# A change to a kernel

A Trainium2 kernel in raw Bass. Each change is traced through the code before it is run; then its result is given, and at the end why.

## The inputs

From the reference program:

~~~python
kernel_name = 'mk_flamingo_gated_d2_seqx_r8_e60e9b'
~~~

The reference program's inputs, by name, type and shape:

~~~text
x: float32 [16, 56, 128]
ctx_1024: float32 [16, 1500, 128]
mask_1x1xSxS2_ik0: int32 [1, 1, 56, 1500]
g_xattn: float32 [2]
g_ffn: float32 [2]
L0_xattn_Wq: float32 [128, 1024]
L0_xattn_bq: float32 [1024]
L0_xattn_Wk: float32 [128, 1024]
L0_xattn_bk: float32 [1024]
L0_xattn_Wv: float32 [128, 1024]
L0_xattn_bv: float32 [1024]
L0_xattn_Wo: float32 [1024, 128]
L0_xattn_bo: float32 [128]
L0_ffn_Wg: float32 [128, 8]
L0_ffn_W1: float32 [8, 128, 512]
L0_ffn_b1: float32 [8, 512]
L0_ffn_W2: float32 [8, 512, 128]
L0_ffn_b2: float32 [8, 128]
L1_xattn_w_q: float32 [128, 128]
L1_xattn_w_k: float32 [128, 128]
L1_xattn_w_v: float32 [128, 128]
L1_xattn_w_o: float32 [128, 128]
L1_ffn_Wr: float32 [8, 128]
L1_ffn_W1: float32 [8, 512, 128]
L1_ffn_W2: float32 [8, 128, 256]
~~~

## The kernel

This version passes the check below. Parts that the changes do not touch are left out, as marked.

~~~python
import concourse.bass as bass
from concourse import mybir
from contextlib import ExitStack
F32 = mybir.dt.float32
BF16 = mybir.dt.bfloat16
I32 = mybir.dt.int32
ALU = mybir.AluOpType
ACT = mybir.ActivationFunctionType
AX = mybir.AxisListType.X
P = 128
NB, NQ, C = 16, 56, 128
NK = 1500
KC, KP = 12, 125
H = 16
TOK = NB * NQ
HALF = TOK // 2
TILES = H * NQ // P
STEPS = NB * TILES
PAIR = 2 * TILES
BANKK = 500
DH0, DH1 = 64, 8
E = 8
FF0, FF1 = 512, 256
TOPK = TOK * 2 // E
EPS = 1e-5
T1 = H // 2
R1 = 2 * NQ
STEPS1 = NB * T1
W1T = 2 * DH1
VW = W1T + 1
KS_ROWS = 107
SHIFT_ROW = 96
KS_LOADS = 16 * 3 * T1
STACK = (0, 32, 64)
FIRST_ITEM = (0, 2, 4, 6, 7)
SECOND_ITEM = {0: 1, 1: 3, 2: 5, 4: 8}
MASK_ROWS = ((16, 0, 16), (48, 16, 16), (80, 32, 16), (99, 48, 8))
MASKED = -float(2 ** 100)
SHIFTS = [27, 23, 19, 15, 11, 7, 3, 0]
def least(eng, sem, value):
    if isinstance(value, int) and value <= 0:
        return
    eng.wait_ge(sem, value)
def apart(eng, done):
    eng.wait_ge(done, 1)
def first_loop_last(eng, count, body):
    body(0)
    with eng.Fori(1, count - 1) as i:
        body(i)
    body(count - 1)
def flamingo(nc, x, ctx_d, mask_d, g_xattn, g_ffn, Wq, bq, Wk, bk, Wv, bv, Wo, bo,
             Wg, W1, b1, W2, b2, w_q, w_k, w_v, w_o, Wr, V1, V2, out):
    stack = ExitStack()
    with stack:
        def sb(name, shape, dt=F32):
            return stack.enter_context(nc.sbuf_tensor(name, shape, dt))
        sems = {}
        def sem(name):
            if name not in sems:
                sems[name] = stack.enter_context(nc.semaphore(name))
            return sems[name]
        xT = sb("xT", [P, TOK])
        xn = sb("xn", [P, TOK])
        sq = sb("sq", [P, TOK])
# ... lines 65 to 80 left out
        tril = sb("tril", [P, E, E])
        rep = sb("repeat_ident", [NQ, HALF], BF16)
        keep = sb("keep", [NQ, 2])
        repk = sb("repeat_keep", [NQ, HALF], BF16)
        ones_q = sb("ones_q", [NQ, P], BF16)
        place_m = sb("place_mask_rows", [NQ, 112], BF16)
        parity_c = sb("parity_columns", [P, 2])
        parity_r = sb("parity_rows", [R1, W1T])
        merge = sb("merge_rows", [R1, NQ])
        tail = sb("tail_rows", [3, NK], BF16)
        mbias = sb("mask_bias", [NQ, NK], BF16)
        stage = sb("stage", [P, 2, FF0])
        wl1 = sb("L1_proj", [P, 4, C])
        wl1T = sb("L1_proj_T", [P, 4, C])
        woT = wl1T[:, 3, :]
        kvs = sb("kv_split", [P, 2, 2, C], BF16)
        bias_c = sb("bias_columns", [P, 64])
        U = sb("U", [P, H])
        qbias = sb("qbias", [P, H])
        prod = sb("bq_bk", [P, H])
        rrow = sq[0:H, :]
        rtile = sb("rtile", [STEPS, P])
        rcol = sb("rcol", [P, STEPS])
        crow = sb("crow", [H, 1])
        mx = sb("mx", [P, 4])
        mh = sb("minus_max_halves", [R1, 2, 2], BF16)
        on1 = sb("outputs_scaled1", [R1, T1 * W1T])
        identb = sb("ident_bf16", [P, P], BF16)
        nb = sb("nb", [P, 2])
        sums = sb("sums", [P, 2, 3])
        den = sb("den", [P, 2])
        gates = sb("gates", [P, 4])
        eps_c = sb("eps", [P, 1])
# ... lines 114 to 129 left out
        cols = sb("cols", [P, 8])
        q32 = qo[:, :, :].rearrange("p a n -> p (a n)").bitcast(F32)
        raw = {}
        at = 0
# ... lines 134 to 149 left out
        ks = qflat[:, 0:2 * T1 * NK].rearrange("p (a j n) -> p a j n", a=2, j=T1)
        kT = qflat[:, 2 * T1 * NK:2 * T1 * NK + 2 * NK].rearrange("p (a n) -> p a n", a=2)
        qs = W12[:, :, :, :].rearrange("p a b n -> p (a b n)")[:, 0:STEPS1 * R1]
        pt1 = pr32[0:KP, 0:2 * KC * R1].rearrange("p (a n) -> p a n", a=2)
        vals = [m[0:KP, :, :].rearrange("p a n -> p (a n)").bitcast(F32)[:, 0:KC * T1 * VW].rearrange(
            "p (c j w) -> p c j w", c=KC, j=T1) for m in (Ms, Ns)]
        wqs = stage[:, :, :].rearrange("p a n -> p (a n)").bitcast(BF16)[:, 0:2 * T1 * 112].rearrange(
            "p (a j m) -> p a j m", a=2, j=T1)
        aT = xn[:, :]
        mask_i = pr32[0:NQ, 0:NK].bitcast(I32)
        r_dram = nc.dram_tensor("r_rows", [NB, H, NQ], F32, kind="Internal").ap()
        ps = stack.enter_context(nc.psum_tensor("ps", [P, 8 * 512], F32))
        def bank(k, n=512, p=P):
            return ps[0:p, k * 512:k * 512 + n]
        block = stack.enter_context(nc.Block())
        def fold_part(dst, a, g):
            v = dst[:, a, :].rearrange("p (a c s n) -> p a c s n", a=2, s=2, n=C)
            return v[:, g % 4 // 2, :, g % 2, :]
        BQ, BK, BV, BO, OB = 0, 8, 16, 24, 25
        def blocks_of(name, n, width=P):
            return [raw[name][:, width * k:width * (k + 1)] for k in range(n)]
# ... lines 171 to 186 left out
        NG = len(groups)
        split_before = [sum(g[4] is not None for g in groups[:k]) for k in range(NG + 1)]
        def context_load(sp, b, parity, want):
            sp.dma_start(cx[:, parity, :], ctx_d[b].rearrange("(p c) d -> p (c d)", c=KC)).then_inc(sem("ld_cx"), 16)
        @block.sync
        def _(sp):
# ... lines 193 to 211 left out
            def pair(i):
                for m in range(2):
                    if not (isinstance(i, int) and i == 0 and m == 0):
                        sp.wait_ge(sem("a0_O"), PAIR * i + TILES * m)
                    context_load(sp, (2 * i + m + 1) % NB if isinstance(i, int) else 2 * i + (m + 1), (m + 1) % 2, 0)
# ... lines 217 to 219 left out
            sp.wait_ge(sem("a0_O"), STEPS)
            sp.dma_start(cx[:, 1, :], ctx_d[1].rearrange("(p c) d -> p (c d)", c=KC)).then_inc(sem("ldc1"), 16)
            sp.wait_ge(sem("x_2"), 2)
            sp.wait_ge(sem("mbias"), 1)
            for a in range(2):
                for r0, q0, nq in MASK_ROWS:
                    sp.dma_start(ks[r0:r0 + nq, a], mbias[q0:q0 + nq, :].unsqueeze(1).broadcast_to([nq, T1, NK])
                                 ).then_inc(sem(f"ks_fixed{a}"), 16)
                sp.dma_start(ks[SHIFT_ROW:SHIFT_ROW + 3, a], tail[:, :].unsqueeze(1).broadcast_to([3, T1, NK])
                             ).then_inc(sem(f"ks_fixed{a}"), 16)
            def stack_keys(parity):
                for r0, part in zip(STACK, (0, 0, 1)):
                    for j in range(T1):
                        sp.dma_start(ks[r0:r0 + W1T, parity, j, :], kT[W1T * j:W1T * (j + 1), part, :]
                                     ).then_inc(sem(f"ks{parity}"), 16)
            sp.wait_ge(sem("k0_lo"), 3)
            stack_keys(0)
            def pair1(i):
                for m in range(2):
                    b = 2 * i + m
                    if not (isinstance(i, int) and b >= NB - 2):
                        least(sp, sem("p_lo"), 6 * b - 3)
                        sp.dma_start(cx[:, m, :], ctx_d[2 * i + (m + 2)].rearrange("(p c) d -> p (c d)", c=KC)
                                     ).then_inc(sem(f"ldc{m}"), 16)
                    if not (isinstance(i, int) and b == NB - 1):
                        sp.wait_ge(sem("p_lo"), 12 * i + (6 * m + 6))
                        stack_keys(1 - m)
            first_loop_last(sp, NB // 2, pair1)
            sp.wait_ge(sem("out_rows"), 2)
            sp.dma_start(out.rearrange("b q c -> (b q) c").rearrange("(t p) c -> p t c", p=P),
                         xn[:, :].rearrange("p (t c) -> p t c", c=C)).then_inc(sem("stored"), 16)
            sp.wait_ge(sem("stored"), 16)
        @block.gpsimd
        def _(pool):
            chain = [0]
            def link(ins):
                chain[0] += 1
                ins.then_inc(sem("pool_chain"), 1)
                pool.wait_ge(sem("pool_chain"), chain[0])
            def small(dst, src, name="ld_small"):
                pool.dma_start(dst, src).then_inc(sem(name), 16)
# ... lines 261 to 273 left out
            pool.affine_select(out=ident[:, :], in_=ident[:, :], compare_op=ALU.not_equal, fill=1.0, base=0,
                               pattern=[[-1, P]], channel_multiplier=1).then_inc(sem("ident"), 1)
            pool.wait_ge(sem("ident"), 1)
            pool.tensor_copy(identb[:, :], ident[:, :])
            pool.memset(mean_w[:, :], 1.0 / C)
            pool.memset(eps_c[:, :], EPS)
            pool.memset(ones_c[:, :], 1.0)
            link(pool.memset(prod[:, :], 0.0))
            for t in (parity_c, parity_r, ones_q, tail):
                pool.memset(t[:, :], 1.0)
            pool.memset(merge[:, :], 0.0)
            pool.memset(place_m[:, :], 0.0)
            pool.memset(tril[:, :, :], 1.0)
            link(pool.memset(block1[:, :], 1.0))
            link(pool.memset(rep[:, :], 0.0))
            blk = block1[:, :].rearrange("p (b j) -> p b j", j=16)
            link(pool.affine_select(out=blk, in_=blk, compare_op=ALU.is_ge, fill=0.0, base=0,
                                    pattern=[[-16, 8], [0, 16]], channel_multiplier=1))
            link(pool.affine_select(out=blk, in_=blk, compare_op=ALU.is_ge, fill=0.0, base=15,
                                    pattern=[[16, 8], [0, 16]], channel_multiplier=-1))
            for r0 in STACK:
                v = parity_c[r0:r0 + W1T, 0:1]
                link(pool.affine_select(out=v, in_=v, compare_op=ALU.is_ge, fill=0.0, base=DH1 - 1,
                                        pattern=[[0, 1]], channel_multiplier=-1))
                v = parity_c[r0:r0 + W1T, 1:2]
                link(pool.affine_select(out=v, in_=v, compare_op=ALU.is_ge, fill=0.0, base=-DH1,
                                        pattern=[[0, 1]], channel_multiplier=1))
            for s_, v in enumerate((parity_r[:, 0:DH1], parity_r[:, DH1:W1T])):
                link(pool.affine_select(out=v, in_=v, compare_op=ALU.is_ge, fill=0.0, base=-NQ if s_ else NQ - 1,
                                        pattern=[[0, DH1]], channel_multiplier=1 if s_ else -1))
                link(pool.affine_select(out=merge[:, :], in_=merge[:, :], compare_op=ALU.not_equal, fill=1.0, base=-NQ * s_,
                                        pattern=[[-1, NQ]], channel_multiplier=1))
            for r0, q0, nq in MASK_ROWS:
                v = place_m[:, r0:r0 + nq]
                link(pool.affine_select(out=v, in_=v, compare_op=ALU.not_equal, fill=1.0, base=-q0,
                                        pattern=[[-1, nq]], channel_multiplier=1))
            link(pool.affine_select(out=tril[:, :, :], in_=tril[:, :, :], compare_op=ALU.is_ge, fill=0.0, base=-1,
                                    pattern=[[1, E], [-1, E]], channel_multiplier=0))
# ... lines 312 to 316 left out
            pool.memset(valid[:, 0:7], 1.0)
            pool.iota(pj[:, :], pattern=[[0, 16]], base=0, channel_multiplier=1).then_inc(sem("consts"), 1)
            pool.wait_ge(sem("folds0"), 8)
            def split_expert(e):
# ... lines 321 to 327 left out
                for k, ws in enumerate((W1s, W2s)):
                    pool.wait_ge(sem(f"ld_stage{k}"), 16 * (e + 1))
                    pool.tensor_copy(ws[:, 0, bass.ds(e * FF0, FF0)], stage[:, k, :]).then_inc(sem("w_hi"), 1)
                    pool.wait_ge(sem("w_hi"), 2 * e + (k + 1))
                    pool.tensor_tensor(ws[:, 1, bass.ds(e * FF0, FF0)], stage[:, k, :],
                                       ws[:, 0, bass.ds(e * FF0, FF0)], ALU.subtract).then_inc(sem("w_lo"), 1)
            first_loop_last(pool, E, split_expert)
            pool.wait_ge(sem("prep_a"), NG)
# ... lines 336 to 347 left out
                def lows(e):
                    for k in range(units):
                        pool.wait_ge(sem(f"f{L}_hi"), units * e + (k + 1))
                        pool.tensor_tensor(hid_s[:, 1, k % 4, :], hid[:, k % 4, :], hid_s[:, 0, k % 4, :],
                                           ALU.subtract).then_inc(sem(f"f{L}_lo"), 1)
                first_loop_last(pool, E, lows)
        def head_view(a, h, half):
            v = qo[:, a, :].rearrange("c (b h q) -> c b h q", h=H, q=NQ)
            return v[:, 8 * half:8 * half + 8, h, :]
        def three(pe, dst, w, m, start=True, stop=True):
            pe.matmul(dst, w(0), m(0), start=start, stop=False, skip_group_check=True)
            pe.matmul(dst, w(0), m(1), start=False, stop=False, skip_group_check=True)
            return pe.matmul(dst, w(1), m(0), start=False, stop=stop, skip_group_check=True)
        def pe_norm(pe, k):
            for h in range(2):
                if k:
                    pe.wait_ge(sem(f"x_{k}"), h + 1)
                pe.matmul(bank(h, HALF), mean_w[:, :], xT[:, HALF * h:HALF * (h + 1)],
                          start=True, stop=True).then_inc(sem("n_mean"), 1)
            for h in range(2):
                pe.wait_ge(sem("n_sq"), 2 * k + h + 1)
                pe.matmul(bank(2 + h, HALF), mean_w[:, :], sq[:, HALF * h:HALF * (h + 1)],
                          start=True, stop=True).then_inc(sem("n_var"), 1)
        def pe_fold_queries(pe, L):
            pe.wait_ge(sem("n_lo"), 2)
            pe.wait_ge(sem("M0"), 4)
            def two_heads(i):
                for k in range(4):
                    h, half = 2 * i + k // 2, k % 2
                    least(pe, sem(f"q{L}_lo"), 4 * i + (k - 3))
                    three(pe, bank(4 + k, HALF), lambda a: Ms[:, a, bass.ds(h * C, C)],
                          lambda a: xn_s[:, a, HALF * half:HALF * (half + 1)]).then_inc(sem(f"q{L}"), 1)
            first_loop_last(pe, H // 2, two_heads)
        def scores_bank(pe, L, s, n, j):
            parity = (n // TILES) % 2
            for k, (a, b) in enumerate(((0, 0), (0, 1), (1, 0))):
                last = pe.matmul(bank(j, BANKK), qo[:, a, bass.ds(s * P, P)], cT[:, parity, b, BANKK * j:BANKK * (j + 1)],
                                 start=k == 0, stop=k == 2)
            last.then_inc(sem(f"a{L}_S"), 1)
# ... lines 387 to 430 left out
        def pe_attention(pe, L):
            pe.wait_ge(sem(f"q{L}_lo"), 2 * H)
            for j in range(3):
                scores_bank(pe, L, 0, 0, j)
            def pair(i):
                for n in range(PAIR):
                    pe_step(pe, L, i, n)
            first_loop_last(pe, NB // 2, pair)
            pe.wait_ge(sem(f"a{L}_on"), STEPS)
            pe.transpose(bank(6 + (STEPS - 1) % 2)[:, 384:512], o_n[:, (STEPS - 1) % 2, :], ident[:, :]
                         ).then_inc(sem(f"a{L}_OT"), 1)
        def keys_mm(pe, dst, parity, g):
            return three(pe, dst, lambda a: kvs[:, a, 0, :], lambda a: cT[:, parity, a, BANKK * g:BANKK * (g + 1)])
        def values_mm(pe, dst, parity, g):
            for c in range(4):
                k = 4 * g + c
                last = three(pe, dst[0:KP, C * c:C * (c + 1)], lambda a: cT[:, parity, a, KP * k:KP * (k + 1)],
                             lambda a: kvs[:, a, 1, :])
            return last
        def pe_stack_queries(pe):
            pe.wait_ge(sem("n_lo"), 6)
            def two_tiles(i):
                for k in range(4):
                    j, half = 2 * i + k // 2, k % 2
                    least(pe, sem("qs_lo"), 4 * i + (k - 3))
                    dst = bank(4 + k, HALF, KS_ROWS)
                    three(pe, dst, lambda a: wqs[:, a, j, 0:KS_ROWS] if isinstance(j, int) else
                          wqs[:, a].rearrange("p j m -> p (j m)")[:, bass.ds(j * 112, KS_ROWS)],
                          lambda a: xn_s[:, a, HALF * half:HALF * (half + 1)], stop=False)
                    pe.matmul(dst, place_m[:, 0:KS_ROWS], rep[:, :], start=False, stop=True, skip_group_check=True
                              ).then_inc(sem("qs_mm"), 1)
            first_loop_last(pe, T1 // 2, two_tiles)
        def tile_scores(pe, tau, n):
            j, parity = n % T1, n // T1 % 2
            for g in range(3):
                last = pe.matmul(bank(g, BANKK, R1), qs[0:KS_ROWS, bass.ds(tau * R1, R1)],
                                 ks[0:KS_ROWS, parity, j, BANKK * g:BANKK * (g + 1)], start=True, stop=True)
                if g:
                    last.then_inc(sem("b_Sq"), 1)
        def ahead(i, n, d):
            return not (isinstance(i, int) and 2 * T1 * i + n + d >= STEPS1)
        def prepares(i, n):
            return not (isinstance(i, int) and 2 * i + n // T1 == NB - 1)
        def next_item(pe, i, n, k):
            b = 2 * i + n // T1
            par = 1 - n // T1
            if k == 0:
                least(pe, sem("p_hi"), 9 * b)
                pe.wait_ge(sem(f"ldc{par}"), 16 * i + 16)
            elif k <= 6:
                pe.wait_ge(sem("p_lo"), 6 * b + k)
# ... lines 482 to 484 left out
                least(pe, sem("om_done"), b)
# ... lines 486 to 494 left out
        def pe_step1(pe, i, n):
# ... lines 496 to 498 left out
            if ahead(i, n, 2):
                pe.wait_ge(sem("b_m"), tau + 2)
                if j == T1 - 2:
                    pe.wait_ge(sem(f"ks{1 - n // T1}"), KS_LOADS * (i + n // T1) + KS_LOADS)
                tile_scores(pe, tau + 2, (n + 2) % (2 * T1))
            for g in range(3):
                least(pe, sem("b_E"), 3 * tau + (g - 2))
                if g == 0:
                    pe.wait_ge(sem("b_sh"), tau + 1)
                if g == 2 and ahead(i, n, 1):
                    shift(pe, tau + 1, n + 1)
# ... lines 510 to 519 left out
                next_item(pe, i, n, SECOND_ITEM[j])
            if j == 3 and not (isinstance(b, int) and b == 0):
                if prep:
                    pe.wait_ge(sem("p_hi"), 9 * b + 7)
                else:
                    pe.wait_ge(sem("p_hi"), 9 * (NB - 1))
                merge_outputs(pe, b)
        def shift(pe, tau, n):
            pe.wait_ge(sem("b_h"), tau + 1)
            pe.transpose(bank(5)[0:2, 4 * R1:4 * R1 + R1 // 2].bitcast(BF16), mh[:, n % 2, :], identb[0:R1, 0:R1]
                         ).then_inc(sem("b_shT"), 1)
        def outputs(pe, i, n):
            tau = 2 * T1 * i + n
            t = (n - 1) % (2 * T1)
            j, par = t % T1, t // T1
            pe.wait_ge(sem("b_E"), 3 * tau)
            if j == 0:
                least(pe, sem("on_done"), 2 * i + n // T1)
            for k in range(KC):
                last = pe.matmul(bank(6)[0:R1, VW * j:VW * (j + 1)], pt1[:, t % 2, R1 * k:R1 * (k + 1)],
                                 vals[par][:, k, j, :], start=k == 0, stop=k == KC - 1)
            last.then_inc(sem("b_O"), 1)
        def merge_outputs(pe, b):
            pe.wait_ge(sem("on_done"), b)
            pe.matmul(bank(7, NQ), on1[:, :], merge[:, :], start=True, stop=True).then_inc(sem("om_mm"), 1)
        def pe_attention1(pe):
            pe.wait_ge(sem("qs_lo"), 2 * T1)
            pe.wait_ge(sem("v_ones"), 1)
            for a in range(2):
                pe.wait_ge(sem(f"ks_fixed{a}"), 80)
            pe.wait_ge(sem("ks0"), KS_LOADS)
            tile_scores(pe, 0, 0)
            pe.wait_ge(sem("b_m"), 1)
            tile_scores(pe, 1, 1)
            shift(pe, 0, 0)
            def pair(i):
                for n in range(2 * T1):
                    pe_step1(pe, i, n)
            first_loop_last(pe, NB // 2, pair)
            outputs(pe, NB // 2, 0)
            pe.wait_ge(sem("om_done"), NB - 1)
            merge_outputs(pe, NB)
        def pe_project(pe, L):
            pe.wait_ge(sem(f"a{L}_olo"), STEPS)
            pe.wait_ge(sem("N0"), 4)
            for half in range(2):
                for h in range(H):
                    last = three(pe, bank(4 + half, HALF).rearrange("p (b q) -> p b q", q=NQ), lambda a: Ns[:, a, h * C:(h + 1) * C],
                                 lambda a: head_view(a, h, half), start=h == 0, stop=h == H - 1)
                last.then_inc(sem(f"proj{L}"), 1)
        def pe_experts(pe, L):
# ... lines 571 to 585 left out
            def expert(e):
                for k in range(units):
# ... lines 588 to 597 left out
                    if L == 0 and k == 4:
                        pe.wait_ge(sem("tk_flag"), e + 1)
                        pe.matmul(bank(0, 1), block1[:, :], flag[:, 0:1], start=True, stop=True).then_inc(sem("tk_sum"), 1)
            if L == 0:
                pe.wait_ge(sem("w_lo"), 2 * E)
# ... lines 603 to 679 left out
            pe.wait_ge(sem("om_done"), NB)
# ... lines 681 to 699 left out
        def act_norm(act, k):
            for h in range(2):
                act.wait_ge(sem("n_var"), 2 * k + h + 1)
                act.activation(sq[:, HALF * h:HALF * (h + 1)], bank(2 + h, HALF), ACT.Sqrt, bias=eps_c[:, :]
                               ).then_inc(sem("n_sd"), 1)
            for h in range(2):
                act.wait_ge(sem("n_xn"), 2 * k + h + 1)
                act.activation(xn_s[:, 0, HALF * h:HALF * (h + 1)], xn[:, HALF * h:HALF * (h + 1)], ACT.Copy
                               ).then_inc(sem("n_hi"), 1)
        def act_fold_queries(act, L):
            def two_heads(i):
                for k in range(4):
                    h, half = 2 * i + k // 2, k % 2
                    act.wait_ge(sem(f"q{L}"), 4 * i + (k + 1))
                    apart(act, sem("prep"))
                    act.activation(head_view(0, h, half) if isinstance(h, int) else dyn_head(0, h, half),
                                   bank(4 + k, HALF).rearrange("p (b q) -> p b q", q=NQ),
                                   ACT.Identity, bias=qbias[:, bass.ds(h, 1)]).then_inc(sem(f"q{L}_hi"), 1)
            first_loop_last(act, H // 2, two_heads)
        def dyn_head(a, h, half):
            v = qo[:, a, :].rearrange("c (b n) -> c b n", n=H * NQ)
            return v[:, 8 * half:8 * half + 8, bass.ds(h * NQ, NQ)]
        def act_exp(act, L, s, n):
            act.wait_ge(sem(f"a{L}_nb"), s + 1)
            for j in range(3):
                act.activation(pr[:, n % 2, BANKK * j:BANKK * (j + 1)], bank(j, BANKK), ACT.Exp, bias=nb[:, n % 2:n % 2 + 1],
                               accum_out=sums[:, n % 2, j:j + 1]).then_inc(sem(f"a{L}_E"), 1)
        def context_share(L, i, n):
            t = n % TILES
            if not 2 <= t <= 5 or (L == 1 and isinstance(i, int) and i == NB // 2 - 1 and n >= TILES):
                return None
            return 1 - (n // TILES) % 2, 3 * KP * (t - 2)
        def act_out_hi(act, L, i, n):
            s = PAIR * i + n
            act.wait_ge(sem(f"a{L}_OT"), s)
            b = bank(6 + (n + 1) % 2)
            share = context_share(L, i, n)
            if share:
                act.activation(cT[:, share[0], 0, share[1]:share[1] + 3 * KP], b[:, 0:3 * KP], ACT.Copy)
            else:
                apart(act, sem("prep"))
            act.activation(qo[:, 0, bass.ds(s * P - P, P)], b[:, 384:512], ACT.Copy).then_inc(sem(f"a{L}_ohi"), 1)
# ... lines 742 to 761 left out
        def qs_part(r0, r1, j, half, s_):
            v = qs[r0:r1].rearrange("p (b n) -> p b n", n=T1 * R1)
            return v[:, 8 * half:8 * half + 8, bass.ds(j * R1 + s_ * NQ, NQ)]
        def act_values(act, parity, g, k, done):
            act.activation(vals[parity][:, 4 * g:4 * g + 4, :, 0:W1T],
                           bank(k)[0:KP, :].rearrange("p (c j d) -> p c j d", c=4, j=T1), ACT.Copy).then_inc(sem(done), 1)
        def act_experts(act, L):
            units = 8 if L == 0 else 4
            def hidden(e, v):
                k, de = v % units, v // units
                f, half = k // 2, k % 2
                act.wait_ge(sem(f"f{L}_up"), units * e + (v + 1))
                if L == 0:
                    act.activation(hid[:, k % 4, :], bank(2 + k % 4, HALF), ACT.Gelu,
                                   bias=b1_now[:, 4 * de + f:4 * de + f + 1]).then_inc(sem("f0_h"), 1)
                else:
                    least(act, sem("f1_h"), 4 * e + (v - 1))
                    act.activation(sel_silu(k % 2), bank(4 + k % 2, HALF), ACT.Silu).then_inc(sem("f1_silu"), 1)
            def biases(e):
                act.wait_ge(sem("b1_now"), e + 1)
# ... lines 782 to 802 left out
        def sel_silu(k):
            return sq[:, HALF * k:HALF * (k + 1)]
        def half_of(t, h):
            return t[:, HALF * h:HALF * (h + 1)]
        @block.scalar
        def _(act):
            for k, (load, srcs, rows, f32, split, col) in enumerate(groups):
# ... lines 810 to 816 left out
                else:
                    act.activation(split[:, 0, col:col + n], src, ACT.Copy).then_inc(sem("prep_a"), 1)
            for g in range(8):
                act.wait_ge(sem("fold_mm"), g + 1)
# ... lines 821 to 839 left out
            for g in range(3):
                act.wait_ge(sem("k0_mm"), g + 1)
                act.activation(kT[:, 0, BANKK * g:BANKK * (g + 1)], bank(g, BANKK), ACT.Copy).then_inc(sem("k0_hi"), 1)
            for g in range(3):
                act.wait_ge(sem("v0_mm"), g + 1)
                act_values(act, 0, g, 3 + g, "v0_out")
            act_norm(act, 2)
            def two_tiles(i):
                for k in range(4):
                    j, half = 2 * i + k // 2, k % 2
                    act.wait_ge(sem("qs_mm"), 4 * i + (k + 1))
                    apart(act, sem("prep"))
                    for s_ in range(2):
                        last = act.activation(qs_part(0, KS_ROWS, j, half, s_),
                                              bank(4 + k, HALF, KS_ROWS).rearrange("p (b q) -> p b q", q=NQ),
                                              ACT.Copy, scale=parity_c[0:KS_ROWS, s_:s_ + 1])
                    last.then_inc(sem("qs_hi"), 1)
            first_loop_last(act, T1 // 2, two_tiles)
            act.wait_ge(sem("b_shT"), 1)
            act.activation(qs[SHIFT_ROW:SHIFT_ROW + 2, 0:R1], shift_rows, ACT.Copy).then_inc(sem("b_sh"), 1)
            def item(i, n, k):
                b = 2 * i + n // T1
                act.wait_ge(sem("p_mm"), 9 * b + (k + 1))
                if k < 3:
                    act.activation(cT[:, 0, 0, BANKK * k:BANKK * (k + 1)], bank(7, BANKK), ACT.Copy).then_inc(sem("p_hi"), 1)
                elif k < 6:
                    act.activation(kT[:, 0, BANKK * (k - 3):BANKK * (k - 2)], bank(7, BANKK), ACT.Copy).then_inc(sem("p_hi"), 1)
                else:
                    act_values(act, 1 - n // T1, k - 6, 7, "p_hi")
            def pair1(i):
                for n in range(2 * T1):
                    tau, j = 2 * T1 * i + n, n % T1
                    if (j - 1) in SECOND_ITEM and prepares(i, n):
                        item(i, n, SECOND_ITEM[j - 1])
                    for g in range(3):
                        act.wait_ge(sem("b_St"), 3 * tau + (g + 1))
                        act.activation(pt1[:, n % 2, 4 * R1 * g:4 * R1 * (g + 1)], bank(3 + g)[0:KP, 0:4 * R1], ACT.Exp
                                       ).then_inc(sem("b_E"), 1)
                    if ahead(i, n, 1):
                        act.wait_ge(sem("b_shT"), tau + 2)
                        apart(act, sem("prep"))
                        act.activation(qs[SHIFT_ROW:SHIFT_ROW + 2, bass.ds(tau * R1 + R1, R1)], shift_rows, ACT.Copy
                                       ).then_inc(sem("b_sh"), 1)
                    if prepares(i, n) and j < 5:
                        item(i, n, FIRST_ITEM[j])
            first_loop_last(act, NB // 2, pair1)
            act_norm(act, 3)
            act.wait_ge(sem("lg_rel"), 1)
            act.activation(half_of(acc, 0)[:, 0:56], half_of(tmp, 0)[:, 64:120], ACT.Exp).then_inc(sem("lg_exp"), 1)
            act_experts(act, 1)
        @block.vector
        def _(dve):
            chain = [0]
            def link(ins):
                chain[0] += 1
                ins.then_inc(sem("dve_chain"), 1)
                dve.wait_ge(sem("dve_chain"), chain[0])
            def minus(dst, src, hi, scale=None):
                if scale is None:
                    return dve.tensor_tensor(dst, src, hi, ALU.subtract)
                return dve.scalar_tensor_tensor(dst, src, scale, hi, ALU.mult, ALU.subtract)
            def norm(k):
                for h in range(2):
                    dve.wait_ge(sem("n_mean"), 2 * k + h + 1)
                    link(dve.tensor_tensor(half_of(xn, h), half_of(xT, h), bank(h, HALF), ALU.subtract))
                    dve.tensor_tensor(half_of(sq, h), half_of(xn, h), half_of(xn, h), ALU.mult).then_inc(sem("n_sq"), 1)
                for h in range(2):
                    dve.wait_ge(sem("n_sd"), 2 * k + h + 1)
                    link(dve.reciprocal(half_of(sq, h), half_of(sq, h)))
                    if k == 2:
                        link(dve.tensor_tensor(half_of(xn, h), half_of(xn, h), half_of(sq, h), ALU.mult))
                        dve.wait_ge(sem("keep_mm"), 1)
                        dve.tensor_tensor(half_of(xn, h), half_of(xn, h), bank(6, HALF), ALU.mult).then_inc(sem("n_xn"), 1)
                    else:
                        dve.tensor_tensor(half_of(xn, h), half_of(xn, h), half_of(sq, h), ALU.mult).then_inc(sem("n_xn"), 1)
                for h in range(2):
                    dve.wait_ge(sem("n_hi"), 2 * k + h + 1)
                    minus(half_of(xn_s[:, 1, :], h), half_of(xn, h), half_of(xn_s[:, 0, :], h)).then_inc(sem("n_lo"), 1)
            def fold_queries(L):
                def two_heads(i):
                    for k in range(4):
                        h, half = 2 * i + k // 2, k % 2
                        dve.wait_ge(sem(f"q{L}_hi"), 4 * i + (k + 1))
                        dve.scalar_tensor_tensor(dyn_head(1, h, half), bank(4 + k, HALF).rearrange("p (b q) -> p b q", q=NQ),
                                                 qbias[:, bass.ds(h, 1)], dyn_head(0, h, half), ALU.add, ALU.subtract
                                                 ).then_inc(sem(f"q{L}_lo"), 1)
                first_loop_last(dve, H // 2, two_heads)
            def maxima(L, s, n, part):
                if part == 0:
                    dve.wait_ge(sem(f"a{L}_S"), 3 * s + 2)
# ... lines 930 to 945 left out
            def out_lo(L, i, n):
                s = PAIR * i + n
                dve.wait_ge(sem(f"a{L}_ohi"), s)
                b = bank(6 + (n + 1) % 2)
                share = context_share(L, i, n)
                if share:
                    cols_ = slice(share[1], share[1] + 3 * KP)
                    minus(cT[:, share[0], 1, cols_], b[:, 0:3 * KP], cT[:, share[0], 0, cols_]).then_inc(sem(f"cT{L}"), 1)
                minus(qo[:, 1, bass.ds(s * P - P, P)], b[:, 384:512], qo[:, 0, bass.ds(s * P - P, P)]).then_inc(sem(f"a{L}_olo"), 1)
# ... lines 955 to 977 left out
            def residual(L, k):
                for h in range(2):
                    dve.wait_ge(sem(f"proj{L}"), h + 1)
                    if L == 0:
                        link(dve.tensor_scalar(half_of(sq, h), bank(4 + h, HALF), bias_c[:, OB:OB + 1], gates[:, 0:1],
                                               ALU.add, ALU.mult))
                    else:
                        link(dve.tensor_scalar(half_of(sq, h), bank(4 + h, HALF), gates[:, 1:2], None, ALU.mult))
                    dve.tensor_tensor(half_of(xT, h), half_of(xT, h), half_of(sq, h), ALU.add).then_inc(sem(f"x_{k}"), 1)
            def experts(L, round_of=None):
                units = 8 if L == 0 else 4
                def high(e, v):
                    k, de = v % units, v // units
                    if L == 1:
                        dve.wait_ge(sem("f1_silu"), 4 * e + (v + 1))
                        least(dve, sem("f1_lo"), 4 * e + (v - 3))
                        dve.tensor_tensor(hid[:, k % 4, :], bank(2 + k % 2, HALF), sel_silu(k % 2), ALU.mult
                                          ).then_inc(sem("f1_h"), 1)
                    dve.wait_ge(sem(f"f{L}_h"), units * e + (v + 1))
                    least(dve, sem(f"f{L}_Y"), units * e + (v - 3))
                    dve.tensor_copy(hid_s[:, 0, k % 4, :], hid[:, k % 4, :]).then_inc(sem(f"f{L}_hi"), 1)
                def biases(e):
                    dve.wait_ge(sem("f0_h"), 8 * e + 2)
                    dve.tensor_scalar(b1_now[:, :], b1c[:, bass.ds(4 * e, 8)], 0.0, None, ALU.add).then_inc(sem("b1_now"), 1)
                def expert(e):
                    if L == 0 and not (isinstance(e, int) and e == 0):
                        biases(e)
                    for k in range(units):
                        if not (isinstance(e, int) and e == E - 1 and k >= units - 2):
                            high(e, k + 2)
                        if round_of:
                            round_of(e, k)
# ... lines 1010 to 1070 left out
            SC = DH0 ** -0.5
# ... lines 1072 to 1081 left out
            link(dve.tensor_scalar(prefix[:, :], jsh[:, 0:1], 0, None, ALU.bitwise_and))
            dve.tensor_copy(Wg_rep[:, :, :], wg_raw[:, :].unsqueeze(2).broadcast_to([P, E, 16])).then_inc(sem("bias_cols"), 1)
            dve.wait_ge(sem("N0"), 4)
            dve.wait_ge(sem("M0"), 4)
# ... lines 1086 to 1112 left out
            dve.tensor_scalar(mbias[:, :].rearrange("q (c p) -> q c p", p=KP), mask_i.rearrange("q (p c) -> q c p", c=KC),
                              0.0, MASKED, ALU.is_equal, ALU.mult).then_inc(sem("mbias"), 1)
            dve.wait_ge(sem("mbias"), 1)
            link(dve.reduce_max(keep[:, 0:1], mbias[:, :], AX))
            link(dve.tensor_scalar(keep[:, 1:2], keep[:, 0:1], 0.0, None, ALU.is_ge))
            dve.tensor_scalar(repk[:, :], rep[:, :], keep[:, 1:2], None, ALU.mult).then_inc(sem("repk"), 1)
            for a in range(2):
                last = dve.memset(vals[a][:, :, :, W1T:VW], 1.0)
            last.then_inc(sem("v_ones"), 1)
            for g in range(3):
                dve.wait_ge(sem("k0_hi"), g + 1)
                c_ = slice(BANKK * g, BANKK * (g + 1))
                minus(kT[:, 1, c_], bank(g, BANKK), kT[:, 0, c_]).then_inc(sem("k0_lo"), 1)
            norm(2)
            def two_tiles(i):
                for k in range(4):
                    j, half = 2 * i + k // 2, k % 2
                    dve.wait_ge(sem("qs_hi"), 4 * i + (k + 1))
                    lo = slice(STACK[1], STACK[1] + W1T)
                    for s_ in range(2):
                        dst = qs_part(lo.start, lo.stop, j, half, s_)
                        last = dve.scalar_tensor_tensor(dst, bank(4 + k, HALF)[lo].rearrange("p (b q) -> p b q", q=NQ),
                                                        parity_c[lo, s_:s_ + 1], dst, ALU.mult, ALU.subtract)
                    last.then_inc(sem("qs_lo"), 1)
            first_loop_last(dve, T1 // 2, two_tiles)
            def maxima1(tau, n):
                dve.wait_ge(sem("b_Sq"), 2 * tau + 1)
                dve.tensor_reduce(mx[0:R1, 0:1], ps[0:R1, 0:1024].rearrange("p (j k) -> p j k", k=512)[:, :, 0:BANKK],
                                  mybir.AxisListType.XY, ALU.max)
                dve.wait_ge(sem("b_Sq"), 2 * tau + 2)
                dve.reduce_max(mx[0:R1, 1:2], bank(2, BANKK, R1), AX).then_inc(sem("b_m"), 1)
                dve.wait_ge(sem("b_m"), tau + 1)
                dve.tensor_scalar(mx[0:R1, 2:3], mx[0:R1, 0:1], mx[0:R1, 1:2], -1.0, ALU.max, ALU.mult).then_inc(sem("b_c"), 1)
                dve.wait_ge(sem("b_c"), 2 * tau + 1)
                dve.tensor_copy(mh[:, n % 2, 0:1], mx[0:R1, 2:3]).then_inc(sem("b_c"), 1)
                dve.wait_ge(sem("b_c"), 2 * tau + 2)
                dve.tensor_tensor(mh[:, n % 2, 1:2], mx[0:R1, 2:3], mh[:, n % 2, 0:1], ALU.subtract).then_inc(sem("b_h"), 1)
            def item(i, n, k):
                b = 2 * i + n // T1
                dve.wait_ge(sem("p_hi"), 9 * b + (k + 1))
                c_ = slice(BANKK * (k % 3), BANKK * (k % 3 + 1))
                hi, lo = (cT[:, 0, 0, c_], cT[:, 0, 1, c_]) if k < 3 else (kT[:, 0, c_], kT[:, 1, c_])
                minus(lo, bank(7, BANKK), hi).then_inc(sem("p_lo"), 1)
            def scale_outputs(b):
                dve.wait_ge(sem("b_O"), T1 * b)
                o = bank(6)[0:R1, 0:T1 * VW].rearrange("p (j w) -> p j w", w=VW)
                o1 = on1[:, :].rearrange("p (j w) -> p j w", w=W1T)
                dve.reciprocal(cols[0:R1, :].unsqueeze(2), o[:, :, W1T:VW]).then_inc(sem("on_r"), 1)
                dve.wait_ge(sem("on_r"), 2 * b - 1)
                dve.tensor_tensor(o1, o[:, :, 0:W1T], cols[0:R1, :].unsqueeze(2).broadcast_to([R1, T1, W1T]), ALU.mult
                                  ).then_inc(sem("on_r"), 1)
                dve.wait_ge(sem("on_r"), 2 * b)
                dve.tensor_tensor(o1, o1, parity_r[:, :].unsqueeze(1).broadcast_to([R1, T1, W1T]), ALU.mult
                                  ).then_inc(sem("on_done"), 1)
            def keep_outputs(b):
                dve.wait_ge(sem("om_mm"), b)
                dve.tensor_scalar(aT[:, bass.ds(NQ * b - NQ, NQ)], bank(7, NQ), 0.0, None, ALU.add).then_inc(sem("om_done"), 1)
            maxima1(0, 0)
            maxima1(1, 1)
            def pair1(i):
                for n in range(2 * T1):
                    tau, j, b = 2 * T1 * i + n, n % T1, 2 * i + n // T1
                    if 1 <= j < 4 and prepares(i, n):
                        item(i, n, SECOND_ITEM[j - 1])
                    if j == 1 and not (isinstance(b, int) and b == 0):
                        scale_outputs(b)
                    if j == 4 and not (isinstance(b, int) and b == 0):
                        keep_outputs(b)
                    if ahead(i, n, 2):
                        maxima1(tau + 2, n)
                    if prepares(i, n) and j < 3:
                        item(i, n, FIRST_ITEM[j])
            first_loop_last(dve, NB // 2, pair1)
            scale_outputs(NB)
            keep_outputs(NB)
            residual(1, 3)
            norm(3)
            T7 = 7
            lg = tmp[:, 0:56]
            rel = tmp[:, 64:120]
            ex = acc[:, 0:56]
# ... lines 1194 to 1208 left out
            link(dve.tensor_reduce(top, v3(lg), AX, ALU.max))
            dve.tensor_tensor(v3(rel), v3(lg), top.unsqueeze(2).broadcast_to([P, T7, E]), ALU.subtract).then_inc(sem("lg_rel"), 1)
            dve.wait_ge(sem("lg_exp"), 1)
            link(dve.tensor_tensor(ex, ex, rank, ALU.mult))
            link(dve.tensor_reduce(top, v3(ex), AX, ALU.add))
            link(dve.reciprocal(top, top))
            dve.tensor_tensor(v3(lg), v3(ex), top.unsqueeze(2).broadcast_to([P, T7, E]), ALU.mult).then_inc(sem("rw"), 1)
            dve.wait_ge(sem("rw_T"), 1)
            link(dve.tensor_copy(sel[0:E, 0:512], bank(0)[0:E, :]))
# ... lines 1218 to 1224 left out
_INS = ['x', 'ctx_1024', 'mask_1x1xSxS2_ik0', 'g_xattn', 'g_ffn', 'L0_xattn_Wq', 'L0_xattn_bq', 'L0_xattn_Wk',
# ... lines 1226 to 1228 left out
def kernel(**inputs):
# ... lines 1230 to 1235 left out
    for name in _INS:
        a = _np.ascontiguousarray(inputs[name])
        arrays[f"in_{name}_dram"] = a
        args.append(nc.dram_tensor(f"in_{name}_dram", a.shape, _mybir.dt.from_np(a.dtype), kind="ExternalInput").ap())
    args.append(nc.dram_tensor("out_0_dram", (NB, NQ, C), F32, kind="ExternalOutput").ap())
# ... lines 1241 to 1244 left out
~~~

## The check

Each version is built for the chip and then run in the instruction-level simulator with its race detector on. The run must end, and the outputs must be finite and agree with the reference within bounds. A version can fail by a data race, a semaphore race, a deadlock, NaN or inf, wrong values, a read of memory that it has not written, or a refusal by the build. The simulator fills memory that was never written with NaN and refuses most reads of bytes that still belong to an earlier tile. The race detector takes semaphore waits and drains, with what follows from them, as order. Queue order serves between TensorE's matmuls and transposes, except in the row-tile case below; on another engine it does not order a compute instruction's write after an earlier compute instruction's read, whatever the distance. It also counts as data races, when nothing orders them, two engines on one PSUM bank and 32-partition quadrant, reads included; two matmuls from different row tiles of one tiling mode into one bank and quadrant; and two Pool instructions in which different Q7 cores both read or both write the same 16 partitions, the cores being counted from each operand's start partition. A wait on an engine's compute instruction covers its earlier compute instructions. Most reads of SBUF or PSUM bytes last written under another tensor's name are refused, padding included.

## Change 1, to the kernel above

~~~diff
--- before.py
+++ after.py
@@ -30,7 +30,7 @@
 VW = W1T + 1
 KS_ROWS = 107
 SHIFT_ROW = 96
-KS_LOADS = 16 * 3 * T1
+KS_LOADS = 16 * 3
 STACK = (0, 32, 64)
 FIRST_ITEM = (0, 2, 4, 6, 7)
 SECOND_ITEM = {0: 1, 1: 3, 2: 5, 4: 8}
@@ -85,10 +85,12 @@
         ones_q = sb("ones_q", [NQ, P], BF16)
         place_m = sb("place_mask_rows", [NQ, 112], BF16)
         parity_c = sb("parity_columns", [P, 2])
-        parity_r = sb("parity_rows", [R1, W1T])
-        merge = sb("merge_rows", [R1, NQ])
-        tail = sb("tail_rows", [3, NK], BF16)
-        mbias = sb("mask_bias", [NQ, NK], BF16)
+        pick = sb("pick", [P, 2, 2, 192])
+        o1 = sq[:, 0:4 * R1].rearrange("p (a g n) -> p a g n", a=2, g=2)
+        rsum = sq[:, 4 * R1:4 * R1 + NQ]
+        mask_ones = sb("mask_bias_and_ones", [67, NK], BF16)
+        mbias = mask_ones[0:NQ]
+        tail = mask_ones[64:67]
         stage = sb("stage", [P, 2, FF0])
         wl1 = sb("L1_proj", [P, 4, C])
         wl1T = sb("L1_proj_T", [P, 4, C])
@@ -104,7 +106,6 @@
         crow = sb("crow", [H, 1])
         mx = sb("mx", [P, 4])
         mh = sb("minus_max_halves", [R1, 2, 2], BF16)
-        on1 = sb("outputs_scaled1", [R1, T1 * W1T])
         identb = sb("ident_bf16", [P, P], BF16)
         nb = sb("nb", [P, 2])
         sums = sb("sums", [P, 2, 3])
@@ -158,6 +159,7 @@
         aT = xn[:, :]
         mask_i = pr32[0:NQ, 0:NK].bitcast(I32)
         r_dram = nc.dram_tensor("r_rows", [NB, H, NQ], F32, kind="Internal").ap()
+        k_dram = nc.dram_tensor("k_rows", [P, 2, NK], BF16, kind="Internal").ap()
         ps = stack.enter_context(nc.psum_tensor("ps", [P, 8 * 512], F32))
         def bank(k, n=512, p=P):
             return ps[0:p, k * 512:k * 512 + n]
@@ -227,13 +229,14 @@
                                  ).then_inc(sem(f"ks_fixed{a}"), 16)
                 sp.dma_start(ks[SHIFT_ROW:SHIFT_ROW + 3, a], tail[:, :].unsqueeze(1).broadcast_to([3, T1, NK])
                              ).then_inc(sem(f"ks_fixed{a}"), 16)
-            def stack_keys(parity):
+            def stack_keys(parity, b):
+                sp.dma_start(k_dram, kT[:, :, :]).then_inc(sem("k_out"), 16)
+                sp.wait_ge(sem("k_out"), 16 * b + 16)
                 for r0, part in zip(STACK, (0, 0, 1)):
-                    for j in range(T1):
-                        sp.dma_start(ks[r0:r0 + W1T, parity, j, :], kT[W1T * j:W1T * (j + 1), part, :]
-                                     ).then_inc(sem(f"ks{parity}"), 16)
+                    sp.dma_start(ks[r0:r0 + W1T, parity, :, :], k_dram[:, part, :].rearrange("(j d) n -> d j n", d=W1T)
+                                 ).then_inc(sem(f"ks{parity}"), 16)
             sp.wait_ge(sem("k0_lo"), 3)
-            stack_keys(0)
+            stack_keys(0, 0)
             def pair1(i):
                 for m in range(2):
                     b = 2 * i + m
@@ -243,7 +246,7 @@
                                      ).then_inc(sem(f"ldc{m}"), 16)
                     if not (isinstance(i, int) and b == NB - 1):
                         sp.wait_ge(sem("p_lo"), 12 * i + (6 * m + 6))
-                        stack_keys(1 - m)
+                        stack_keys(1 - m, b + 1)
             first_loop_last(sp, NB // 2, pair1)
             sp.wait_ge(sem("out_rows"), 2)
             sp.dma_start(out.rearrange("b q c -> (b q) c").rearrange("(t p) c -> p t c", p=P),
@@ -279,11 +282,12 @@
             pool.memset(eps_c[:, :], EPS)
             pool.memset(ones_c[:, :], 1.0)
             link(pool.memset(prod[:, :], 0.0))
-            for t in (parity_c, parity_r, ones_q, tail):
-                pool.memset(t[:, :], 1.0)
-            pool.memset(merge[:, :], 0.0)
+            pool.memset(parity_c[:, :], 1.0)
+            pool.memset(ones_q[:, :], 1.0)
+            link(pool.memset(tril[:, :, :], 1.0))
+            link(pool.memset(tail[:, :], 1.0))
+            pool.memset(pick[:, :, :, :], 0.0)
             pool.memset(place_m[:, :], 0.0)
-            pool.memset(tril[:, :, :], 1.0)
             link(pool.memset(block1[:, :], 1.0))
             link(pool.memset(rep[:, :], 0.0))
             blk = block1[:, :].rearrange("p (b j) -> p b j", j=16)
@@ -298,11 +302,11 @@
                 v = parity_c[r0:r0 + W1T, 1:2]
                 link(pool.affine_select(out=v, in_=v, compare_op=ALU.is_ge, fill=0.0, base=-DH1,
                                         pattern=[[0, 1]], channel_multiplier=1))
-            for s_, v in enumerate((parity_r[:, 0:DH1], parity_r[:, DH1:W1T])):
-                link(pool.affine_select(out=v, in_=v, compare_op=ALU.is_ge, fill=0.0, base=-NQ if s_ else NQ - 1,
-                                        pattern=[[0, DH1]], channel_multiplier=1 if s_ else -1))
-                link(pool.affine_select(out=merge[:, :], in_=merge[:, :], compare_op=ALU.not_equal, fill=1.0, base=-NQ * s_,
-                                        pattern=[[-1, NQ]], channel_multiplier=1))
+            for s_ in range(2):
+                for kind in range(2):
+                    v = pick[:, kind, s_, 64:128].rearrange("p (j x) -> p j x", x=W1T)[:, :, DH1 * s_:DH1 * (s_ + 1)]
+                    link(pool.affine_select(out=v, in_=v, compare_op=ALU.not_equal, fill=1.0, base=-W1T if kind else -DH1 * s_,
+                                            pattern=[[-32, 4], [0 if kind else -1, DH1]], channel_multiplier=1))
             for r0, q0, nq in MASK_ROWS:
                 v = place_m[:, r0:r0 + nq]
                 link(pool.affine_select(out=v, in_=v, compare_op=ALU.not_equal, fill=1.0, base=-q0,
@@ -523,7 +527,7 @@
                     pe.wait_ge(sem("p_hi"), 9 * b + 7)
                 else:
                     pe.wait_ge(sem("p_hi"), 9 * (NB - 1))
-                merge_outputs(pe, b)
+                merge_outputs(pe, b, 1 - n // T1)
         def shift(pe, tau, n):
             pe.wait_ge(sem("b_h"), tau + 1)
             pe.transpose(bank(5)[0:2, 4 * R1:4 * R1 + R1 // 2].bitcast(BF16), mh[:, n % 2, :], identb[0:R1, 0:R1]
@@ -533,15 +537,19 @@
             t = (n - 1) % (2 * T1)
             j, par = t % T1, t // T1
             pe.wait_ge(sem("b_E"), 3 * tau)
-            if j == 0:
-                least(pe, sem("on_done"), 2 * i + n // T1)
+            least(pe, sem("b_ev"), tau - 1)
             for k in range(KC):
-                last = pe.matmul(bank(6)[0:R1, VW * j:VW * (j + 1)], pt1[:, t % 2, R1 * k:R1 * (k + 1)],
-                                 vals[par][:, k, j, :], start=k == 0, stop=k == KC - 1)
+                last = pe.matmul(bank(6, R1, VW), vals[par][:, k, j, :], pt1[:, t % 2, R1 * k:R1 * (k + 1)],
+                                 start=k == 0, stop=k == KC - 1)
             last.then_inc(sem("b_O"), 1)
-        def merge_outputs(pe, b):
-            pe.wait_ge(sem("on_done"), b)
-            pe.matmul(bank(7, NQ), on1[:, :], merge[:, :], start=True, stop=True).then_inc(sem("om_mm"), 1)
+        def merge_outputs(pe, b, par):
+            pe.wait_ge(sem("b_ev"), T1 * b)
+            for kind in range(2):
+                for g in range(2):
+                    for s_ in range(2):
+                        last = pe.matmul(bank(7)[:, 64 * kind:64 * kind + NQ], pick[:, kind, s_, 64 * (1 - g):64 * (1 - g) + P],
+                                         o1[:, par, g, NQ * s_:NQ * (s_ + 1)], start=g + s_ == 0, stop=g + s_ == 2)
+            last.then_inc(sem("om_mm"), 1)
         def pe_attention1(pe):
             pe.wait_ge(sem("qs_lo"), 2 * T1)
             pe.wait_ge(sem("v_ones"), 1)
@@ -558,7 +566,7 @@
             first_loop_last(pe, NB // 2, pair)
             outputs(pe, NB // 2, 0)
             pe.wait_ge(sem("om_done"), NB - 1)
-            merge_outputs(pe, NB)
+            merge_outputs(pe, NB, 1)
         def pe_project(pe, L):
             pe.wait_ge(sem(f"a{L}_olo"), STEPS)
             pe.wait_ge(sem("N0"), 4)
@@ -866,9 +874,18 @@
                     act.activation(kT[:, 0, BANKK * (k - 3):BANKK * (k - 2)], bank(7, BANKK), ACT.Copy).then_inc(sem("p_hi"), 1)
                 else:
                     act_values(act, 1 - n // T1, k - 6, 7, "p_hi")
+            def keep_outputs(tau, n):
+                j, par = n % T1, n // T1 % 2
+                if isinstance(tau, int) and tau == 0:
+                    act.wait_ge(sem("o1_zero"), 1)
+                act.wait_ge(sem("b_O"), tau + 1)
+                act.activation(o1[32 * (j % 4):32 * (j % 4) + VW, par, j // 4, :], bank(6, R1, VW), ACT.Copy
+                               ).then_inc(sem("b_ev"), 1)
             def pair1(i):
                 for n in range(2 * T1):
                     tau, j = 2 * T1 * i + n, n % T1
+                    if not (isinstance(tau, int) and tau < 2):
+                        keep_outputs(tau - 2, (n - 2) % (2 * T1))
                     if (j - 1) in SECOND_ITEM and prepares(i, n):
                         item(i, n, SECOND_ITEM[j - 1])
                     for g in range(3):
@@ -883,6 +900,8 @@
                     if prepares(i, n) and j < 5:
                         item(i, n, FIRST_ITEM[j])
             first_loop_last(act, NB // 2, pair1)
+            for tau in (STEPS1 - 2, STEPS1 - 1):
+                keep_outputs(tau, tau % (2 * T1))
             act_norm(act, 3)
             act.wait_ge(sem("lg_rel"), 1)
             act.activation(half_of(acc, 0)[:, 0:56], half_of(tmp, 0)[:, 64:120], ACT.Exp).then_inc(sem("lg_exp"), 1)
@@ -1124,6 +1143,7 @@
                 c_ = slice(BANKK * g, BANKK * (g + 1))
                 minus(kT[:, 1, c_], bank(g, BANKK), kT[:, 0, c_]).then_inc(sem("k0_lo"), 1)
             norm(2)
+            dve.memset(sq[:, 0:4 * R1], 0.0).then_inc(sem("o1_zero"), 1)
             def two_tiles(i):
                 for k in range(4):
                     j, half = 2 * i + k // 2, k % 2
@@ -1154,19 +1174,10 @@
                 hi, lo = (cT[:, 0, 0, c_], cT[:, 0, 1, c_]) if k < 3 else (kT[:, 0, c_], kT[:, 1, c_])
                 minus(lo, bank(7, BANKK), hi).then_inc(sem("p_lo"), 1)
             def scale_outputs(b):
-                dve.wait_ge(sem("b_O"), T1 * b)
-                o = bank(6)[0:R1, 0:T1 * VW].rearrange("p (j w) -> p j w", w=VW)
-                o1 = on1[:, :].rearrange("p (j w) -> p j w", w=W1T)
-                dve.reciprocal(cols[0:R1, :].unsqueeze(2), o[:, :, W1T:VW]).then_inc(sem("on_r"), 1)
-                dve.wait_ge(sem("on_r"), 2 * b - 1)
-                dve.tensor_tensor(o1, o[:, :, 0:W1T], cols[0:R1, :].unsqueeze(2).broadcast_to([R1, T1, W1T]), ALU.mult
-                                  ).then_inc(sem("on_r"), 1)
-                dve.wait_ge(sem("on_r"), 2 * b)
-                dve.tensor_tensor(o1, o1, parity_r[:, :].unsqueeze(1).broadcast_to([R1, T1, W1T]), ALU.mult
-                                  ).then_inc(sem("on_done"), 1)
-            def keep_outputs(b):
                 dve.wait_ge(sem("om_mm"), b)
-                dve.tensor_scalar(aT[:, bass.ds(NQ * b - NQ, NQ)], bank(7, NQ), 0.0, None, ALU.add).then_inc(sem("om_done"), 1)
+                dve.reciprocal(rsum[:, :], bank(7)[:, 64:64 + NQ]).then_inc(sem("rsum"), 1)
+                dve.wait_ge(sem("rsum"), b)
+                dve.tensor_tensor(aT[:, bass.ds(NQ * b - NQ, NQ)], bank(7, NQ), rsum[:, :], ALU.mult).then_inc(sem("om_done"), 1)
             maxima1(0, 0)
             maxima1(1, 1)
             def pair1(i):
@@ -1174,17 +1185,14 @@
                     tau, j, b = 2 * T1 * i + n, n % T1, 2 * i + n // T1
                     if 1 <= j < 4 and prepares(i, n):
                         item(i, n, SECOND_ITEM[j - 1])
-                    if j == 1 and not (isinstance(b, int) and b == 0):
+                    if j == 4 and not (isinstance(b, int) and b == 0):
                         scale_outputs(b)
-                    if j == 4 and not (isinstance(b, int) and b == 0):
-                        keep_outputs(b)
                     if ahead(i, n, 2):
                         maxima1(tau + 2, n)
                     if prepares(i, n) and j < 3:
                         item(i, n, FIRST_ITEM[j])
             first_loop_last(dve, NB // 2, pair1)
             scale_outputs(NB)
-            keep_outputs(NB)
             residual(1, 3)
             norm(3)
             T7 = 7
~~~

### Trace

1. The diff, in order.
   - `KS_LOADS` drops from 384 to 48.
   - `parity_r`, `merge`, `on1` and the separate `tail` and `mbias` go. `pick` [P,2,2,192] and `mask_ones` [67,NK] come. `o1` and `rsum` are views of `sq`, columns 0:448 and 448:504.
   - `k_dram` [P,2,NK] is new. `stack_keys` goes kT to DRAM to `ks`, with semaphore `k_out`.
   - Pool constants: memsets reordered and linked; affine_selects on `pick`.
   - PE: `outputs` writes [17,112] into bank 6 and waits `b_ev`; `merge_outputs` issues eight matmuls into bank 7.
   - ACT: new `keep_outputs` evacuates bank 6 to `o1`.
   - DVE: a memset of `sq`, and a new `scale_outputs` that reads bank 7 twice.

2. Space per partition. Added: `pick` 2·2·192·4 = 3072 B. Removed: 64 + 224 + 512 B, plus one 3000 B row, as `mask_ones` replaces two. The net is 728 B less.

3. Key staging. `sp.dma_start(k_dram, kT[:, :, :])` adds 16 to `k_out`, then `sp.wait_ge(sem("k_out"), 16 * b + 16)`. Item 0 waits 16; item 1 (b+1 = 1) waits 32; item 15 waits 256. One such DMA is in flight at a time, so the full count means landed, as the Trainium skill's DMA page asks before a dependent DMA. The view `"(j d) n -> d j n"` with d=16 gives [16,8,1500], matching `ks[r0:r0+16, parity, :, :]`; channel 16j+d lands where `kT[W1T*j:...]` landed before. The partition walk on the SBUF side is dim 0 only. Both sides are BF16.

4. Counts on `ks`. Each call posts 3 DMAs, 48. PE at item 2i waits `ks1` ≥ 48i+48, which is the (i+1)th odd item; at item 2i+1 it waits `ks0` ≥ 48(i+1)+48, counting item 0. These agree.

5. Can the next `k_dram` write overtake the reads of the last one? SP waits `p_lo` 6b+6 first. Those increments follow PE's items of item b, and PE waited for the `ks` count of item b at j==6 of item b−1 (or before the loop for b=0). That wait covers the three `k_dram` reads. The overwrite of `kT` by ACT follows the same wait, and the `ks` DMAs were issued after `k_out`, so the read of `kT` is also behind it.

6. Pool memsets. `tail` starts at partition 64, so core 0 serves partitions 64 to 66, while a memset from partition 0 has core 4 there. `link(pool.memset(tril...))` waits before it, covering the earlier memsets, and `link(pool.memset(tail...))` waits after it. `pick` and `place_m` follow, and the linked `block1` and `rep` cover them before any affine_select. Pool's ordering hazard is closed on both sides.

7. Contents of `pick`. For kind 0 the zero condition is p − 32j − x − 8s = 0 on the view columns 64+16j+8s+x, so row 32j+8s+x feeds column 16j+8s+x. For kind 1 it is p = 32j+16, the ones column of `vals` (W1T=16), repeated for 8 columns. With g=0 the slice 64:192 puts the nonzero 64 columns at outputs 0..63; with g=1 the slice 0:128 puts them at 64..127. That is head tile j = 4g+jj, channel 16j, as wanted. `o1[..., NQ*s:NQ*(s+1)]` is the query block of the matching head.

8. Accumulation flags in bank 7. Per kind: start on (0,0), continue on (0,1) and (1,0), then (1,1). `stop=g + s_ == 2` is met only at (1,1). Kind 1's start clears the bank's bits when kind 0 is complete, so nothing is lost. In bank 6 the 12 matmuls of a tile form one group.

9. Bank 6 hand-over. `outputs` at step tau writes tile tau−1 and waits `b_ev` ≥ tau−1, which is tiles 0..tau−2 evacuated. ACT's iteration tau starts with `keep_outputs(tau-2)`, waiting `b_O` ≥ tau−1, produced in PE step tau−1. First trips: tau=1 needs nothing; tau=2 needs `b_ev` 1, supplied by ACT iteration 2 after `b_O` 1. Middle, tau=64: `b_ev` 63, ACT iteration 64 evacuates tile 62 on `b_O` 63. Last: `outputs(NB//2, 0)` has tau=128 and needs 127; ACT after the loop keeps 126 on `b_O` 127, then 127 on 128. Does that knot with the items? PE's part of step tau−1 never needs ACT iteration tau beyond that, as far as the printed lines show; `next_item` and `pe_step1` are partly left out.

10. Reuse of `o1`. Tile n has par n//8; the merge at item b takes 1 − n//8, the previous item, after `b_ev` ≥ 8b. ACT rewrites that half first at tile 0 of item b+1, after its `b_O`, which PE posts after the merge at j==3 of item b. The final merge passes par 1 for item 15 and waits 128.

11. Initial bytes of `o1`. Rows 17..31 of each quadrant are never evacuated, and zero times NaN would poison. `dve.memset(sq[:, 0:4 * R1], 0.0)` covers all four blocks on 128 rows, and ACT waits `o1_zero` before tile 0. Does the memset race with DVE's own reads of `sq` in `norm(2)`? DVE waits `n_hi` 6, ACT issued that after `n_xn` 6, so those reads are finished; PE's variance reads precede `n_sd`.

12. Operand rules. ACT writes start partitions 0, 32, 64, 96 with 17 rows from PSUM rows 0..16, a fp32 read. DVE's multiply has one PSUM input and one SBUF input. Matmul operands are fp32 with K=125 and K=128.

13. `rsum` and bank 7. The reciprocal posts `rsum`, DVE waits b, then multiplies and posts `om_done`. The next reciprocal waits `om_mm` b+1. PE waits `om_done` b in `next_item` before reusing bank 7, and `om_done` NB−1 before the last merge, so the multiply's read is behind. `residual(1, 3)` overwrites `sq` only after `proj1`, which PE starts after `om_done` NB.

14. Removed `on_done` and `on_r`: all printed waits on them are removed with them. Other uses of `merge`, `parity_r` or `on1` in the left-out lines cannot be seen. `pick` is made before the last `place_m` select, and PE already needs `place_m` earlier, so its readiness follows.

15. Weighing. No printed line gives a fault. The riskiest new access is PE's full 128-row read of `o1`, closed by the `o1_zero` wait and `pe.wait_ge(sem("b_ev"), T1 * b)`; next is the DRAM round trip, closed by `k_out`. The forecast is that the version will pass.

Verdict before the run: it passes the check (chance of passing: 88 in 100).

### Result

The version passed the check.

## Why change 1 passed

A near version failed with a data race:

~~~text
RaceCondition: Serialization hazard (Pool instruction with Q7 core 4 writing SBUF partitions 64-79 then Pool instruction with Q7 core 0 writing SBUF partitions 64-79): the earlier instruction is Pool instruction #25 and engine Pool is only synchronized with Pool instructions through #24 when the current instruction issues; two Q7 cores both reading, or both writing, the same 16 SBUF partitions at the same time can corrupt data and hang the Pool engine (seen on trn2 hardware). Make the Pool engine wait for the earlier instruction's completion before it issues the current one.
Earlier instruction:
[cut]
~~~

From that version to this one:

~~~diff
--- before.py
+++ after.py
@@ -283,9 +283,10 @@
             pool.memset(ones_c[:, :], 1.0)
             link(pool.memset(prod[:, :], 0.0))
-            for t in (parity_c, ones_q, tail):
-                pool.memset(t[:, :], 1.0)
+            pool.memset(parity_c[:, :], 1.0)
+            pool.memset(ones_q[:, :], 1.0)
+            link(pool.memset(tril[:, :, :], 1.0))
+            link(pool.memset(tail[:, :], 1.0))
             pool.memset(pick[:, :, :, :], 0.0)
             pool.memset(place_m[:, :], 0.0)
-            pool.memset(tril[:, :, :], 1.0)
             link(pool.memset(block1[:, :], 1.0))
             link(pool.memset(rep[:, :], 0.0))
~~~

The most fragile place is the new `tail`. The change makes it `mask_ones[64:67]`, so its Pool operand starts at partition 64 and core 0 serves partitions 64 to 66. A memset over 128 partitions from partition 0 has core 4 on 64 to 79.

The near version's message names that shape: core 4, then core 0, both writing 64-79, with Pool synchronized only through #24. The pair is not printed in full. It is likely the memset of `parity_c`, the first after `link(pool.memset(prod[:, :], 0.0))`, and then that of `tail`. `ones_q` has only NQ = 56 partitions and never reaches 64.

The passing version issues `link(pool.memset(tril[:, :, :], 1.0))` before `tail`, a wait that also covers `parity_c`. The link on `tail` itself orders the later `pick` memset, again 128 partitions from 0.

In the earlier kernel `tail` was its own tensor at partition 0, so core 0 served its three rows and no two cores met.

The rule comes from the message: two different Q7 cores both reading, or both writing, the same 16 partitions need the earlier instruction complete first, and a wait or an explicit drain gives that. The Trainium skill's GPSIMD page likewise says that consecutive Pool instructions are no barrier between cores. A chip run of this version: not run.

The trace in hindsight. The forecast was right. Step 6 decided it: it set `tail` at partition 64 against core 4 of a memset from partition 0, and closed both sides by the links on `tril` and `tail`, the very lines that differ in the near version. Step 11 (`o1_zero`) and step 9 (`b_ev` 127 at tau 128) recount correctly.

Steps 9 and 14 rested in part on left-out lines: the rest of `pe_step1` and `next_item`, other uses of the removed names, and where PE waits for Pool's constants. Step 13's order of `proj1` after `om_done` also runs through left-out lines. The pass settles these doubts for the simulator only.

To carry over. When a change moves a Pool operand to a new start partition, recount which core serves each 16 partitions and check that a completion wait or an explicit drain stands between it and other Pool writes of those partitions (for an input, other Pool reads) by a different core, before and after.
